# Token-id loading at start-up of a hand-synchronised transformer tower (embedding gather, chunked attention, gated feed-forward): semaphores for the two id transfers

A Trainium2 kernel in raw Bass, reviewed for correctness before it was run.

## The reference

~~~python
import numpy as np
import jax
import jax.numpy as jnp
def _softmax(x, axis=-1):
    return jax.nn.softmax(x, axis=axis)
def _gelu(x):
    return jax.nn.gelu(x, approximate=True)
def _silu(x):
    return jax.nn.silu(x)
def _sigmoid(x):
    return jax.nn.sigmoid(x)
def _layernorm(x, axis=-1, eps=1e-05):
    m = jnp.mean(x, axis=axis, keepdims=True)
    v = jnp.var(x, axis=axis, keepdims=True)
    return (x - m) / jnp.sqrt(v + eps)
def _scatter_add(tgt, idx, src, axis=0):
    return tgt.at[idx].add(src)
def _segment_sum(src, seg, n):
    return jax.ops.segment_sum(src, seg, n)
kernel_name = 'mk_lm_tower_d1_tok_ids512_r4_8cd2f6'
def setup_inputs(seed: int=0):
    np.random.seed(seed)
    _w = jnp.asarray
    def _rec_inputs():
        import jax
        import jax.numpy as jnp
        _rk = jax.random.key(seed)
        x = jax.random.randint(jax.random.fold_in(_rk, 1), (32, 256), 0, 1250, jnp.int32)
        return x
    x = _rec_inputs()
    def _L0_tok_setup():
        import jax, jax.numpy as jnp
        import numpy as np
        import math
        D_MODEL = 128
        MAX_LEN = 1250
        def _make_pe(max_len=MAX_LEN, d_model=D_MODEL):
            position = np.arange(max_len, dtype=np.float32)[:, None]
            div_term = np.exp(np.arange(0, d_model, 2, dtype=np.float32) * -(math.log(10000.0) / d_model))
            pe = np.zeros((max_len, d_model), dtype=np.float32)
            pe[:, 0::2] = np.sin(position * div_term)
            pe[:, 1::2] = np.cos(position * div_term)
            return jnp.asarray(pe)
        key = jax.random.key(seed)
        k1, _ = jax.random.split(key)
        delta_t = jax.random.randint(k1, (64, 1024), 0, MAX_LEN, dtype=jnp.int64 if jax.config.read('jax_enable_x64') else jnp.int32)
        pe = _make_pe()
        return {'delta_t': delta_t, 'pe': pe}
    _L0_tok_all = _L0_tok_setup()
    _L0_tok_in = {k: v for k, v in _L0_tok_all.items() if k in ('pe',)}
    del _L0_tok_all
    def _L0_attn_setup():
        import jax, jax.numpy as jnp
        import numpy as np
        B, S, D_IN = (8, 512, 128)
        H = 128
        GAMMA = 0.984375
        CHUNK = 2
        COUNTER = 1
        def _decay_matrix(s, gamma):
            i = jnp.arange(s)
            diff = i[:, None] - i[None, :]
            mask = diff >= 0
            Dm = jnp.where(mask, jnp.float32(gamma) ** jnp.where(mask, diff, 0).astype(jnp.float32), 0.0)
            Dm = Dm / jnp.sqrt(Dm.sum(-1))
            return Dm
        key = jax.random.key(seed)
        k1, k2 = jax.random.split(key, 2)
        x = jax.random.normal(k1, (B, S, D_IN), dtype=jnp.float32)
        W = jax.random.normal(k2, (D_IN, 3 * H), dtype=jnp.float32) * 0.02
        b = jnp.zeros((3 * H,), dtype=jnp.float32)
        return {'x': x, 'W': W, 'b': b}
    _L0_attn_all = _L0_attn_setup()
    _L0_attn_in = {k: v for k, v in _L0_attn_all.items() if k in ('W', 'b')}
    del _L0_attn_all
    def _L0_ffn_setup():
        import jax, jax.numpy as jnp
        import numpy as np
        K = 2
        key = jax.random.key(seed)
        ks = jax.random.split(key, 6)
        B, T, d, E, dff = (2, 512, 128, 8, 512)
        x = jax.random.normal(ks[0], (B, T, d), dtype=jnp.float32)
        Wg = jax.random.normal(ks[1], (d, E), dtype=jnp.float32) * 0.02
        W1 = jax.random.normal(ks[2], (E, d, dff), dtype=jnp.float32) * 0.02
        b1 = jnp.zeros((E, dff), dtype=jnp.float32)
        W2 = jax.random.normal(ks[3], (E, dff, d), dtype=jnp.float32) * 0.02
        b2 = jnp.zeros((E, d), dtype=jnp.float32)
        return {'x': x, 'Wg': Wg, 'W1': W1, 'b1': b1, 'W2': W2, 'b2': b2}
    _L0_ffn_all = _L0_ffn_setup()
    _L0_ffn_in = {k: v for k, v in _L0_ffn_all.items() if k in ('Wg', 'W1', 'b1', 'W2', 'b2')}
    del _L0_ffn_all
    return {'x': x, 'L0_tok_pe': _L0_tok_in['pe'], 'L0_attn_W': _L0_attn_in['W'], 'L0_attn_b': _L0_attn_in['b'], 'L0_ffn_Wg': _L0_ffn_in['Wg'], 'L0_ffn_W1': _L0_ffn_in['W1'], 'L0_ffn_b1': _L0_ffn_in['b1'], 'L0_ffn_W2': _L0_ffn_in['W2'], 'L0_ffn_b2': _L0_ffn_in['b2']}
def reference(x, L0_tok_pe, L0_attn_W, L0_attn_b, L0_ffn_Wg, L0_ffn_W1, L0_ffn_b1, L0_ffn_W2, L0_ffn_b2):
    import jax
    import jax.numpy as jnp
    def _L0_tok_ref(delta_t, pe):
        import jax, jax.numpy as jnp
        import numpy as np
        import math
        D_MODEL = 128
        MAX_LEN = 1250
        def _make_pe(max_len=MAX_LEN, d_model=D_MODEL):
            position = np.arange(max_len, dtype=np.float32)[:, None]
            div_term = np.exp(np.arange(0, d_model, 2, dtype=np.float32) * -(math.log(10000.0) / d_model))
            pe = np.zeros((max_len, d_model), dtype=np.float32)
            pe[:, 0::2] = np.sin(position * div_term)
            pe[:, 1::2] = np.cos(position * div_term)
            return jnp.asarray(pe)
        return pe[delta_t]
    def _L0_attn_ref(x, W, b):
        import jax, jax.numpy as jnp
        import numpy as np
        B, S, D_IN = (8, 512, 128)
        H = 128
        GAMMA = 0.984375
        CHUNK = 2
        COUNTER = 1
        def _decay_matrix(s, gamma):
            i = jnp.arange(s)
            diff = i[:, None] - i[None, :]
            mask = diff >= 0
            Dm = jnp.where(mask, jnp.float32(gamma) ** jnp.where(mask, diff, 0).astype(jnp.float32), 0.0)
            Dm = Dm / jnp.sqrt(Dm.sum(-1))
            return Dm
        Bv, s, d = x.shape
        h = W.shape[1] // 3
        Dm = _decay_matrix(s, GAMMA)
        Dsub = jax.lax.dynamic_slice(Dm, (COUNTER, COUNTER), (CHUNK, CHUNK))
        nc = s // CHUNK
        gc = jnp.float32(GAMMA) ** CHUNK
        gv = jnp.float32(GAMMA) ** (CHUNK - 1 - COUNTER)
        gq = jnp.float32(GAMMA) ** (COUNTER + 1)
        inv_sqrt_h = 1.0 / jnp.sqrt(jnp.float32(h))
        qkv = x @ W + b
        qkv = qkv.reshape(Bv, nc, CHUNK, 3 * h).transpose(1, 0, 2, 3)
        def step(state, qkv_t):
            q, k, v = jnp.split(qkv_t, 3, axis=-1)
            s_new = state * gc + jnp.einsum('bch,bcm->bhm', k, v * gv)
            att = jnp.einsum('bch,bdh->bcd', q, k) * inv_sqrt_h * Dsub
            denom = jnp.maximum(jnp.abs(att.sum(axis=1)), 1.0)
            att = att / denom[:, None, :]
            out = jnp.einsum('bcd,bdh->bch', att, v) + jnp.einsum('bch,bhm->bcm', q, state) * gq
            return (s_new, out)
        state0 = jnp.zeros((Bv, h, h), dtype=x.dtype)
        _, outs = jax.lax.scan(step, state0, qkv)
        return outs.transpose(1, 0, 2, 3).reshape(Bv, s, h)
    def _L0_ffn_ref(x, Wg, W1, b1, W2, b2):
        import jax, jax.numpy as jnp
        import numpy as np
        K = 2
        logits = jnp.einsum('btd,de->bte', x, Wg)
        probs = jax.nn.softmax(logits, axis=-1)
        top_p, _top_i = jax.lax.top_k(probs, K)
        top_p = top_p / jnp.sum(top_p, axis=-1, keepdims=True)
        b2_sum = jnp.sum(b2, axis=0)
        out = jnp.zeros_like(x)
        for i in range(K):
            w_in = x * top_p[..., i:i + 1]
            h = jax.nn.gelu(jnp.einsum('btd,edf->ebtf', w_in, W1) + b1[:, None, None, :], approximate=False)
            out = out + jnp.einsum('ebtf,efd->btd', h, W2) + b2_sum
        return out
    h = _L0_tok_ref(x, L0_tok_pe)
    h = h + _L0_attn_ref(_layernorm(h, axis=-1), L0_attn_W, L0_attn_b)
    h = h + _L0_ffn_ref(_layernorm(h, axis=-1), L0_ffn_Wg, L0_ffn_W1, L0_ffn_b1, L0_ffn_W2, L0_ffn_b2)
    return h
_drawn_inputs = setup_inputs
def setup_inputs(seed=0):
    import zlib
    import numpy as np
    out = dict(_drawn_inputs(seed))
    spreads = {'L0_attn_b': (0.0, 0.1), 'L0_ffn_b1': (0.0, 0.1), 'L0_ffn_b2': (0.0, 0.1)}
    factors = {}
    for name, (base, spread) in spreads.items():
        noise = np.random.default_rng([zlib.crc32(name.encode()), seed]).standard_normal(out[name].shape)
        drawn = base * np.exp(spread * noise) if base else spread * noise
        out[name] = jnp.asarray(drawn.astype(out[name].dtype))
    for name, factor in factors.items():
        out[name] = (out[name] * factor).astype(out[name].dtype)
    return out
~~~

## The kernel before

This version failed with a semaphore race:

~~~text
SemaphoreRace: SP (I-63) increments semaphore 114:ids_in from 16 to 32 and is not ordered after Pool (I-157)'s wait for it >= 16, which can be met by SP (I-52) (incremented it to 16) and also by this update: on hardware the wait may pass after either.
~~~

~~~python
from contextlib import ExitStack
import numpy as np
import concourse.bass as bass
from concourse import mybir
F32 = mybir.dt.float32
F32R = mybir.dt.float32r
I32 = mybir.dt.int32
ALU = mybir.AluOpType
ACT = mybir.ActivationFunctionType
AX_X = mybir.AxisListType.X
P = 128
D = 128
SEQ = 256
BLK = 512
TILES = BLK // P
SEQS = BLK // SEQ
EXPERTS = 8
CHUNKS = 32
TOPK = 2
GAMMA = 0.984375
EPS = 1e-5
LAG = 4
ZBUFS = 4
SCORE_W = 3 * P
POOL_AT = {"rstd1": 1, "rstd2": 18, "exp": 24, "ids": 9, "gather": (10, 11, 12, 13)}
DVE_AT = {"stats1": 0, "moments1": 1, "norm1": 3, "xa_lo": 5, "out": 9, "v": 10, "att0": 12, "att1": 13,
          "att2": 14, "h_mid": 16, "stats2": 17, "moments2": 18, "norm2": 20, "x_lo": 22, "top": 24, "gate": 26}
ACT_AT = {"yT": 3, "xa_hi": 4, "q": 7, "k": 8, "x_hi": 21}
PE_AT = {"xaT": 5, "q": 7, "k": 8, "yT": 9, "v": 10, "scores0": 11, "scores1": 12, "attended": 16, "xT": 22,
         "logits": 24}
ROW_B1, ROW_BQKV, ROW_B2 = 0, CHUNKS, CHUNKS + 3
ROWS = ROW_B2 + EXPERTS
def attention_factors():
    chunk = np.arange(P) // 2
    gap = chunk[None, :] - chunk[:, None]
    diag = np.where(gap > 0, GAMMA ** (2.0 * np.maximum(gap, 0)), 0.0)
    off = GAMMA ** (2.0 * (gap + P // 2))
    between = np.concatenate([diag, off, diag], axis=1)
    norm = [np.sqrt(sum(GAMMA ** k for k in range(i + 1))) for i in range(3)]
    within = np.zeros((P, P))
    for s in range(P):
        for c in range(2):
            t = 2 * (s // 2) + c
            if t >= s:
                within[s, t] = GAMMA ** (t - s) / norm[1 + s % 2] / np.sqrt(float(D))
    return between.astype(np.float32), within.astype(np.float32)
def build(nc, tok, pe, w_qkv, b_qkv, w_gate, w1, b1, w2, b2, between_d, within_d, ident_d, out, gate_d):
    blocks = tok.shape[0] * tok.shape[1] // BLK
    tok_v = tok.rearrange("b (t p) -> p (b t)", p=P)
    out_v = out.rearrange("b (t p) d -> p (b t) d", p=P)
    ctx = ExitStack()
    with ctx:
        ctx.enter_context(nc.allow_non_contiguous_dma(reason="token ids and gate weights: 4-byte elements"))
        def sb(name, shape, dt=F32):
            return ctx.enter_context(nc.sbuf_tensor(name, shape, dt))
        def sem(name):
            return ctx.enter_context(nc.semaphore(name))
        w1_raw = sb("w1_raw", [P, CHUNKS, P])
        w1_hi = sb("w1_hi", [P, CHUNKS, P], F32R)
        w1_lo = sb("w1_lo", [P, CHUNKS, P], F32R)
        w2_sb = sb("w2_sb", [P, CHUNKS, D])
        wa_raw = sb("wa_raw", [P, 3 * D + EXPERTS])
        wa_hi = sb("wa_hi", [P, 3 * D + EXPERTS], F32R)
        wa_lo = sb("wa_lo", [P, 3 * D + EXPERTS], F32R)
        between = sb("between", [P, SCORE_W])
        within = sb("within", [P, P])
        ident = sb("ident", [P, P])
        rows = sb("rows", [ROWS, P])
        cols = sb("cols", [P, ROWS])
        b2_sum = sb("b2_sum", [P, 1])
        b2_twice = sb("b2_twice", [P, 1])
        bv = sb("bv", [P, D])
        minus_half = sb("minus_half", [P, TILES])
        eps = sb("eps", [P, TILES])
        euler = sb("euler", [P, TILES, TOPK])
        ids = sb("ids", [P, blocks * TILES], I32)
        ids_now = sb("ids_now", [P, TILES], I32)
        h_tok = sb("h_tok", [P, 2, TILES, D])
        stats = sb("stats", [P, TILES, 6])
        mean_var = sb("mean_var", [P, TILES, 2])
        var_eps = sb("var_eps", [P, TILES])
        rstd = sb("rstd", [P, TILES])
        xn = sb("xn", [P, TILES, D])
        xa_hi = sb("xa_hi", [P, BLK], F32R)
        xa_lo = sb("xa_lo", [P, BLK], F32R)
        qT = sb("qT", [P, BLK])
        kT = sb("kT", [P, BLK])
        v_sb = sb("v_sb", [P, TILES, D])
        att_in = sb("att_in", [P, TILES, P])
        att = sb("att", [P, SEQS, SCORE_W])
        att_sum = sb("att_sum", [P, TILES])
        att_abs = sb("att_abs", [P, TILES])
        att_den = sb("att_den", [P, TILES])
        att_rden = sb("att_rden", [P, TILES])
        h_mid = sb("h_mid", [P, 2, TILES, D])
        x_hi = sb("x_hi", [P, 2, BLK], F32R)
        x_lo = sb("x_lo", [P, 2, BLK], F32R)
        top = sb("top", [P, TILES, 8])
        top_rel = sb("top_rel", [P, TILES, TOPK])
        top_exp = sb("top_exp", [P, TILES, TOPK])
        top_sum = sb("top_sum", [P, TILES])
        top_rsum = sb("top_rsum", [P, TILES])
        gate = sb("gate", [P, TOPK, TILES])
        gate_all = sb("gate_all", [P, 2, TOPK, BLK])
        zs = sb("zs", [P, ZBUFS, TOPK, BLK])
        g = sb("g", [P, ZBUFS, TOPK, BLK])
        s = sb("s", [P, ZBUFS, BLK])
        yT = sb("yT", [P, BLK])
        o = sb("o", [P, TILES, D])
        z = [ctx.enter_context(nc.psum_tensor(f"z{i}", [P, BLK], F32)) for i in range(ZBUFS)]
        acc = [ctx.enter_context(nc.psum_tensor(f"acc{i}", [P, BLK], F32)) for i in range(2)]
        even = ctx.enter_context(nc.psum_tensor("even", [P, BLK], F32))
        odd = ctx.enter_context(nc.psum_tensor("odd", [P, BLK], F32))
        wa_in, w1_in, w2_in, const_in, rows_in = (sem(n) for n in ("wa_in", "w1_in", "w2_in", "const_in", "rows_in"))
        wa_hi_ok, wa_lo_ok, w1_hi_ok, w1_lo_ok = (sem(n) for n in ("wa_hi_ok", "wa_lo_ok", "w1_hi_ok", "w1_lo_ok"))
        cols_psum, cols_ok, b2_ok, b2_twice_ok, pool_consts = (
            sem(n) for n in ("cols_psum", "cols_ok", "b2_ok", "b2_twice_ok", "pool_consts"))
        ids_in, ids_now_ok, rows_gathered = sem("ids_in"), sem("ids_now_ok"), sem("rows_gathered")
        ln = [{n: sem(f"ln{w}_{n}") for n in ("stats", "moments", "var_eps", "rstd", "normed")} for w in (1, 2)]
        xaT_psum, xa_hi_ok, xa_lo_ok = sem("xaT_psum"), sem("xa_hi_ok"), sem("xa_lo_ok")
        q_psum, q_ok, k_psum, k_ok, v_psum, v_ok = (
            sem(n) for n in ("q_psum", "q_ok", "k_psum", "k_ok", "v_psum", "v_ok"))
        scores, att_in_ok, att_abs_ok, att_den_ok, att_rden_ok, att_between, att_ok = (
            sem(n) for n in ("scores", "att_in_ok", "att_abs_ok", "att_den_ok", "att_rden_ok", "att_between", "att_ok"))
        attended, h_mid_ok = sem("attended"), sem("h_mid_ok")
        xT_psum, x_hi_ok, x_lo_ok = sem("xT_psum"), sem("x_hi_ok"), sem("x_lo_ok")
        logits, top_ok, top_rel_ok, top_exp_ok, top_sum_ok, top_rsum_ok, gate_ok = (
            sem(n) for n in ("logits", "top_ok", "top_rel_ok", "top_exp_ok", "top_sum_ok", "top_rsum_ok", "gate_ok"))
        gate_out, gate_in = sem("gate_out"), sem("gate_in")
        z_ok, zs_ok, g_ok, s_ok = sem("z_ok"), sem("zs_ok"), sem("g_ok"), sem("s_ok")
        mixed, yT_ok, y_psum, o_ok, stored = (sem(n) for n in ("mixed", "yT_ok", "y_psum", "o_ok", "stored"))
        def run_blocks(body_of):
            eng, body = body_of
            body(0, 0)
            with eng.Fori(0, (blocks - 4) // 2) as j:
                body(j * 2 + 1, 1)
                body(j * 2 + 2, 0)
            body(blocks - 3, 1)
            body(blocks - 2, 0, rows_left=False)
            body(blocks - 1, 1, rows_left=False, front_left=False)
        def first(b, n=1):
            return isinstance(b, int) and b < n
        block = ctx.enter_context(nc.Block())
        @block.sync
        def _(sp):
            def spread_gate(a, par):
                sp.wait_ge(gate_ok, a + 1)
                sp.dma_start(gate_d[par].rearrange("k (t p) -> p k t", p=P), gate[:]).then_inc(gate_out, 16)
                sp.wait_ge(gate_out, a * 16 + 16)
                if not first(a, 2):
                    sp.wait_ge(zs_ok, a * CHUNKS - CHUNKS)
                sp.dma_start(gate_all[:, par], gate_d[par:par + 1].broadcast_to([P, TOPK, BLK])).then_inc(gate_in, 16)
            def store(b):
                sp.wait_ge(o_ok, b + 1)
                sp.dma_start(out_v[:, bass.ds(b * TILES, TILES), :], o[:]).then_inc(stored, 16)
            sp.dma_start(ids[:, 0:TILES], tok_v[:, 0:TILES]).then_inc(ids_in, 16)
            sp.dma_start(ident[:], ident_d).then_inc(const_in, 16)
            sp.dma_start(wa_raw[:, 0:3 * D], w_qkv).then_inc(wa_in, 16)
            sp.dma_start(wa_raw[:, 3 * D:], w_gate).then_inc(wa_in, 16)
            sp.dma_start(rows[ROW_BQKV:ROW_B2, :], b_qkv.rearrange("(r d) -> r d", d=P)).then_inc(rows_in, 16)
            sp.dma_start(rows[ROW_B1:ROW_BQKV, :], b1.rearrange("e (c f) -> (e c) f", f=P)).then_inc(rows_in, 16)
            sp.dma_start(rows[ROW_B2:ROWS, :], b2).then_inc(rows_in, 16)
            sp.dma_start(bv[:], b_qkv[2 * D:3 * D].rearrange("(o d) -> o d", o=1).broadcast_to([P, D])
                         ).then_inc(const_in, 16)
            sp.dma_start(between[:], between_d).then_inc(const_in, 16)
            sp.dma_start(within[:], within_d).then_inc(const_in, 16)
            sp.dma_start(w1_raw[:].rearrange("p (e c) f -> p e (c f)", e=EXPERTS),
                         w1.rearrange("e d f -> d e f")).then_inc(w1_in, 16)
            sp.dma_start(ids[:, TILES:], tok_v[:, TILES:]).then_inc(ids_in, 16)
            sp.dma_start(w2_sb[:], w2.rearrange("e (c f) d -> f (e c) d", f=P)).then_inc(w2_in, 16)
            spread_gate(0, 0)
            def body(b, par, rows_left=True, front_left=True):
                if not first(b):
                    store(b - 1)
                if front_left:
                    spread_gate(b + 1, 1 - par)
            run_blocks((sp, body))
            store(blocks - 1)
            sp.wait_ge(stored, 16 * blocks)
        @block.gpsimd
        def _(pool):
            def take_ids(a):
                if not first(a, 2):
                    pool.wait_ge(rows_gathered, a * (16 * TILES))
                pool.tensor_copy(ids_now[:], ids[:, bass.ds(a * TILES, TILES)]).then_inc(ids_now_ok, 1)
            def await_ids(a):
                pool.wait_ge(ids_now_ok, a + 1)
                if not first(a, 2):
                    pool.wait_ge(h_mid_ok, a - 1)
            def gather(a, par, t):
                pool.indirect_dma_start(out=h_tok[:, par, t, :], out_offset=None, in_=pe,
                                        in_offset=bass.IndirectOffsetOnAxis(ap=ids_now[:, t:t + 1], axis=0)
                                        ).then_inc(rows_gathered, 16)
            def rstd_of(w, a):
                pool.wait_ge(ln[w]["moments"], a * TILES + TILES)
                pool.tensor_tensor(var_eps[:], mean_var[:, :, 1], eps[:], ALU.add).then_inc(ln[w]["var_eps"], 1)
                pool.wait_ge(ln[w]["var_eps"], a + 1)
                pool.tensor_tensor(rstd[:], var_eps[:], minus_half[:], ALU.pow).then_inc(ln[w]["rstd"], 1)
            def exps(a):
                pool.wait_ge(top_rel_ok, a + 1)
                pool.tensor_tensor(top_exp[:], euler[:], top_rel[:], ALU.pow).then_inc(top_exp_ok, 1)
            def add(b, c):
                pool.wait_ge(g_ok, b * CHUNKS + (c + 1))
                if not (first(b) and c < ZBUFS):
                    pool.wait_ge(mixed, b * CHUNKS + (c - ZBUFS + 1))
                pool.tensor_tensor(s[:, c % ZBUFS, :], g[:, c % ZBUFS, 0, :], g[:, c % ZBUFS, 1, :],
                                   ALU.add).then_inc(s_ok, 1)
            pool.memset(minus_half[:], -0.5).then_inc(pool_consts, 1)
            pool.memset(eps[:], EPS).then_inc(pool_consts, 1)
            pool.memset(euler[:], float(np.e)).then_inc(pool_consts, 1)
            pool.wait_ge(ids_in, 16)
            take_ids(0)
            await_ids(0)
            for t in range(TILES):
                gather(0, 0, t)
            rstd_of(0, 0)
            pool.wait_ge(ids_in, 32)
            pool.wait_ge(rows_gathered, 16 * TILES)
            take_ids(1)
            await_ids(1)
            for t in range(TILES):
                gather(1, 1, t)
            rstd_of(1, 0)
            exps(0)
            def body(b, par, rows_left=True, front_left=True):
                for c in range(CHUNKS):
                    if rows_left and c == POOL_AT["gather"][0]:
                        await_ids(b + 2)
                    add(b, c)
                    if rows_left and c == POOL_AT["ids"]:
                        take_ids(b + 2)
                    if front_left and c == POOL_AT["rstd1"]:
                        rstd_of(0, b + 1)
                    if rows_left and c in POOL_AT["gather"]:
                        gather(b + 2, par, POOL_AT["gather"].index(c))
                    if front_left and c == POOL_AT["rstd2"]:
                        rstd_of(1, b + 1)
                    if front_left and c == POOL_AT["exp"]:
                        exps(b + 1)
            run_blocks((pool, body))
        @block.scalar
        def _(act):
            b1_col, b_col = cols[:, ROW_B1:ROW_BQKV], cols[:, ROW_BQKV:ROW_B2]
            def round_off(dst, src, done):
                act.activation(dst, src, ACT.Copy).then_inc(done, 1)
            def xa_high(a):
                act.wait_ge(xaT_psum, a + 1)
                round_off(xa_hi[:], even[:], xa_hi_ok)
            def project(a, psum, psum_ok, dst, ok, bias):
                act.wait_ge(psum_ok, a + 1)
                act.activation(dst[:], psum[:], ACT.Identity, bias=bias).then_inc(ok, 1)
            def x_high(a, par):
                act.wait_ge(xT_psum, a + 1)
                round_off(x_hi[:, par, :], even[:], x_hi_ok)
            def y_bias(b, par):
                act.wait_ge(mixed, b * CHUNKS + CHUNKS)
                if not first(b):
                    act.wait_ge(y_psum, b)
                act.activation(yT[:], acc[par][:], ACT.Identity, bias=b2_twice[:, 0:1]).then_inc(yT_ok, 1)
            def gelus(b, c):
                act.wait_ge(zs_ok, b * CHUNKS + (c + 1))
                if not (first(b) and c < ZBUFS):
                    act.wait_ge(s_ok, b * CHUNKS + (c - ZBUFS + 1))
                act.activation(g[:, c % ZBUFS], zs[:, c % ZBUFS], ACT.Gelu,
                               bias=b1_col[:, c:c + 1]).then_inc(g_ok, 1)
            act.wait_ge(wa_in, 32)
            round_off(wa_hi[:], wa_raw[:], wa_hi_ok)
            act.wait_ge(cols_psum, 1)
            act.activation(cols[:], odd[:, 0:ROWS], ACT.Copy).then_inc(cols_ok, 1)
            act.wait_ge(cols_ok, 1)
            xa_high(0)
            act.wait_ge(w1_in, 16)
            for e in range(EXPERTS):
                part = slice(e * CHUNKS // EXPERTS, (e + 1) * CHUNKS // EXPERTS)
                round_off(w1_hi[:, part], w1_raw[:, part], w1_hi_ok)
                if e == 0:
                    project(0, odd, q_psum, qT, q_ok, b_col[:, 0:1])
                    project(0, even, k_psum, kT, k_ok, b_col[:, 1:2])
            x_high(0, 0)
            act.wait_ge(b2_twice_ok, 1)
            def body(b, par, rows_left=True, front_left=True):
                for c in range(CHUNKS):
                    gelus(b, c)
                    if c == ACT_AT["yT"] and not first(b):
                        y_bias(b - 1, 1 - par)
                    if not front_left:
                        continue
                    if c == ACT_AT["xa_hi"]:
                        xa_high(b + 1)
                    if c == ACT_AT["q"]:
                        project(b + 1, odd, q_psum, qT, q_ok, b_col[:, 0:1])
                    if c == ACT_AT["k"]:
                        project(b + 1, even, k_psum, kT, k_ok, b_col[:, 1:2])
                    if c == ACT_AT["x_hi"]:
                        x_high(b + 1, 1 - par)
            run_blocks((act, body))
            y_bias(blocks - 1, 1)
        @block.vector
        def _(dve):
            def statistics(w, a, src, ready, count):
                dve.wait_ge(ready, count)
                for t in range(TILES):
                    dve.bn_stats(stats[:, t, :], src[:, t, :]).then_inc(ln[w]["stats"], 1)
            def await_statistics(w, a):
                dve.wait_ge(ln[w]["stats"], a * TILES + TILES)
            def moments(w, a):
                for t in range(TILES):
                    dve.bn_aggr(mean_var[:, t, :], stats[:, t, :]).then_inc(ln[w]["moments"], 1)
            def normalise(w, a, src):
                dve.wait_ge(ln[w]["rstd"], a + 1)
                for t in range(TILES):
                    dve.tensor_scalar(xn[:, t, :], src[:, t, :], mean_var[:, t, 0:1], rstd[:, t:t + 1],
                                      ALU.subtract, ALU.mult).then_inc(ln[w]["normed"], 1)
            def low(dst, psum, hi, hi_ok, count, done):
                dve.wait_ge(hi_ok, count)
                dve.tensor_tensor(dst, psum, hi.bitcast(F32), ALU.subtract).then_inc(done, 1)
            def v_bias(a):
                dve.wait_ge(v_psum, a + 1)
                dve.tensor_tensor(v_sb[:], even[:].rearrange("p (t d) -> p t d", t=TILES),
                                  bv[:].rearrange("p (o d) -> p o d", o=1).broadcast_to([P, TILES, D]), ALU.add
                                  ).then_inc(v_ok, 1)
            def diagonal(n):
                at = (n % 2) * 2 * P
                return slice(at, at + P)
            def att_seq(a, r):
                bank = (odd, even)[r]
                dve.wait_ge(scores, a * SEQS + (r + 1))
                for n in (2 * r, 2 * r + 1):
                    dve.tensor_tensor_reduce(att_in[:, n, :], bank[:, diagonal(n)], within[:], 1.0, 0.0,
                                             ALU.mult, ALU.add, att_sum[:, n:n + 1]).then_inc(att_in_ok, 1)
                dve.tensor_tensor(att[:, r, :], bank[:, 0:SCORE_W], between[:], ALU.mult).then_inc(att_between, 1)
            def att_norm(a):
                dve.wait_ge(att_in_ok, a * TILES + TILES)
                dve.scalar_tensor_tensor(out=att_abs[:], in0=att_sum[:], scalar=-1.0, in1=att_sum[:],
                                         op0=ALU.mult, op1=ALU.max).then_inc(att_abs_ok, 1)
                dve.wait_ge(att_abs_ok, a + 1)
                dve.tensor_scalar(att_den[:], att_abs[:], 1.0, None, ALU.max).then_inc(att_den_ok, 1)
                dve.wait_ge(att_den_ok, a + 1)
                dve.reciprocal(att_rden[:], att_den[:]).then_inc(att_rden_ok, 1)
                dve.wait_ge(att_rden_ok, a + 1)
                for n in range(TILES):
                    here = att[:, n // 2, diagonal(n)]
                    dve.wait_ge(att_between, a * SEQS + (n // 2 + 1))
                    dve.scalar_tensor_tensor(out=here, in0=att_in[:, n, :], scalar=att_rden[:, n:n + 1], in1=here,
                                             op0=ALU.mult, op1=ALU.add).then_inc(att_ok, 1)
            def residual(a, par):
                dve.wait_ge(attended, a + 1)
                dve.tensor_tensor(h_mid[:, par], odd[:].rearrange("p (t d) -> p t d", t=TILES), h_tok[:, par],
                                  ALU.add).then_inc(h_mid_ok, 1)
            def await_logits(a):
                dve.wait_ge(logits, a + 1)
            def top_two(a):
                for t in range(TILES):
                    dve.max(top[:, t, :], odd[:, t * EXPERTS:(t + 1) * EXPERTS]).then_inc(top_ok, 1)
                dve.wait_ge(top_ok, a * TILES + TILES)
                dve.tensor_tensor(top_rel[:], top[:, :, 0:TOPK], top[:, :, 0:1].broadcast_to([P, TILES, TOPK]),
                                  ALU.subtract).then_inc(top_rel_ok, 1)
            def gates(a):
                dve.wait_ge(top_exp_ok, a + 1)
                dve.tensor_tensor(top_sum[:], top_exp[:, :, 0], top_exp[:, :, 1], ALU.add).then_inc(top_sum_ok, 1)
                dve.wait_ge(top_sum_ok, a + 1)
                dve.reciprocal(top_rsum[:], top_sum[:]).then_inc(top_rsum_ok, 1)
                dve.wait_ge(top_rsum_ok, a + 1)
                if not first(a):
                    dve.wait_ge(gate_out, a * 16)
                dve.tensor_tensor(gate[:], top_exp[:].rearrange("p t k -> p k t"),
                                  top_rsum[:].rearrange("p (o t) -> p o t", o=1).broadcast_to([P, TOPK, TILES]),
                                  ALU.mult).then_inc(gate_ok, 1)
            def finish(b, par):
                dve.wait_ge(y_psum, b + 1)
                if not first(b):
                    dve.wait_ge(stored, b * 16)
                dve.tensor_tensor(o[:], odd[:].rearrange("p (t d) -> p t d", t=TILES), h_mid[:, par],
                                  ALU.add).then_inc(o_ok, 1)
            def scale(b, par, c):
                if c == 0:
                    dve.wait_ge(gate_in, b * 16 + 16)
                dve.wait_ge(z_ok, b * CHUNKS + (c + 1))
                if not (first(b) and c < ZBUFS):
                    dve.wait_ge(g_ok, b * CHUNKS + (c - ZBUFS + 1))
                both = z[c % ZBUFS][:].rearrange("p (o n) -> p o n", o=1).broadcast_to([P, TOPK, BLK])
                dve.tensor_tensor(zs[:, c % ZBUFS], both, gate_all[:, par], ALU.mult).then_inc(zs_ok, 1)
            statistics(0, 0, h_tok[:, 0], rows_gathered, 16 * TILES)
            await_statistics(0, 0)
            moments(0, 0)
            normalise(0, 0, h_tok[:, 0])
            low(wa_lo[:], wa_raw[:], wa_hi[:], wa_hi_ok, 1, wa_lo_ok)
            dve.wait_ge(cols_ok, 1)
            dve.reduce_sum(b2_sum[:], cols[:, ROW_B2:ROWS], AX_X).then_inc(b2_ok, 1)
            dve.wait_ge(b2_ok, 1)
            dve.tensor_scalar(b2_twice[:], b2_sum[:], float(TOPK), None, ALU.mult).then_inc(b2_twice_ok, 1)
            low(xa_lo[:], even[:], xa_hi[:], xa_hi_ok, 1, xa_lo_ok)
            dve.wait_ge(const_in, 64)
            def w1_low(e):
                part = slice(e * CHUNKS // EXPERTS, (e + 1) * CHUNKS // EXPERTS)
                low(w1_lo[:, part], w1_raw[:, part], w1_hi[:, part], w1_hi_ok, e + 1, w1_lo_ok)
            v_bias(0)
            att_seq(0, 0)
            att_seq(0, 1)
            att_norm(0)
            for e in range(EXPERTS // 2):
                w1_low(e)
            residual(0, 0)
            statistics(1, 0, h_mid[:, 0], h_mid_ok, 1)
            await_statistics(1, 0)
            moments(1, 0)
            normalise(1, 0, h_mid[:, 0])
            for e in range(EXPERTS // 2, EXPERTS):
                w1_low(e)
            low(x_lo[:, 0], even[:], x_hi[:, 0], x_hi_ok, 1, x_lo_ok)
            await_logits(0)
            top_two(0)
            gates(0)
            def body(b, par, rows_left=True, front_left=True):
                a, nxt = b + 1, 1 - par
                for c in range(CHUNKS):
                    if front_left and c == DVE_AT["moments1"]:
                        await_statistics(0, a)
                    if front_left and c == DVE_AT["moments2"]:
                        await_statistics(1, a)
                    if front_left and c == DVE_AT["top"]:
                        await_logits(a)
                    scale(b, par, c)
                    if c == DVE_AT["out"] and not first(b):
                        finish(b - 1, nxt)
                    if not front_left:
                        continue
                    if c == DVE_AT["stats1"]:
                        statistics(0, a, h_tok[:, nxt], rows_gathered, a * (16 * TILES) + 16 * TILES)
                    if c == DVE_AT["moments1"]:
                        moments(0, a)
                    if c == DVE_AT["norm1"]:
                        normalise(0, a, h_tok[:, nxt])
                    if c == DVE_AT["xa_lo"]:
                        low(xa_lo[:], even[:], xa_hi[:], xa_hi_ok, a + 1, xa_lo_ok)
                    if c == DVE_AT["v"]:
                        v_bias(a)
                    if c == DVE_AT["att0"]:
                        att_seq(a, 0)
                    if c == DVE_AT["att1"]:
                        att_seq(a, 1)
                    if c == DVE_AT["att2"]:
                        att_norm(a)
                    if c == DVE_AT["h_mid"]:
                        residual(a, nxt)
                    if c == DVE_AT["stats2"]:
                        statistics(1, a, h_mid[:, nxt], h_mid_ok, a + 1)
                    if c == DVE_AT["moments2"]:
                        moments(1, a)
                    if c == DVE_AT["norm2"]:
                        normalise(1, a, h_mid[:, nxt])
                    if c == DVE_AT["x_lo"]:
                        low(x_lo[:, nxt], even[:], x_hi[:, nxt], x_hi_ok, a + 1, x_lo_ok)
                    if c == DVE_AT["top"]:
                        top_two(a)
                    if c == DVE_AT["gate"]:
                        gates(a)
            run_blocks((dve, body))
            finish(blocks - 1, 1)
        @block.tensor
        def _(te):
            def passes(psum, w_hi, w_lo, m_hi, m_lo):
                te.matmul(psum, w_hi, m_hi, start=True, stop=False)
                te.matmul(psum, w_hi, m_lo, start=False, stop=False)
                return te.matmul(psum, w_lo, m_hi, start=False, stop=True)
            def turn(a, normed, bank, bank_free, free_count, done):
                if free_count is not None:
                    te.wait_ge(bank_free, free_count)
                te.wait_ge(normed, a * TILES + TILES)
                for t in range(TILES):
                    tr = te.transpose(bank[:, t * P:(t + 1) * P], xn[:, t, :], ident[:])
                tr.then_inc(done, 1)
            def xa_turn(a):
                turn(a, ln[0]["normed"], even, x_lo_ok, None if first(a) else a, xaT_psum)
            def query(a):
                te.wait_ge(xa_lo_ok, a + 1)
                if not first(a):
                    te.wait_ge(top_rel_ok, a)
                passes(odd[:], wa_hi[:, 0:D], wa_lo[:, 0:D], xa_hi[:], xa_lo[:]).then_inc(q_psum, 1)
            def key(a):
                passes(even[:], wa_hi[:, D:2 * D], wa_lo[:, D:2 * D], xa_hi[:], xa_lo[:]).then_inc(k_psum, 1)
            def y_turn(b):
                te.wait_ge(yT_ok, b + 1)
                for t in range(TILES):
                    tr = te.transpose(odd[:, t * P:(t + 1) * P], yT[:, t * P:(t + 1) * P], ident[:])
                tr.then_inc(y_psum, 1)
            def value(a):
                te.wait_ge(k_ok, a + 1)
                for t in range(TILES):
                    tok_t = slice(t * P, (t + 1) * P)
                    mm = passes(even[:, tok_t], xa_hi[:, tok_t], xa_lo[:, tok_t], wa_hi[:, 2 * D:3 * D],
                                wa_lo[:, 2 * D:3 * D])
                mm.then_inc(v_psum, 1)
            def score(a, r):
                if r == 0:
                    te.wait_ge(q_ok, a + 1)
                    te.wait_ge(k_ok, a + 1)
                    if not first(a):
                        te.wait_ge(o_ok, a - 1)
                else:
                    te.wait_ge(v_ok, a + 1)
                bank, at = (odd, even)[r], r * SEQ
                te.matmul(bank[:, 0:2 * P], kT[:, at:at + P], qT[:, at:at + 2 * P], start=True, stop=True)
                te.matmul(bank[:, 2 * P:3 * P], kT[:, at + P:at + 2 * P], qT[:, at + P:at + 2 * P],
                          start=True, stop=True).then_inc(scores, 1)
            def attend(a):
                te.wait_ge(v_ok, a + 1)
                te.wait_ge(att_ok, a * TILES + TILES)
                for r in range(SEQS):
                    at, t0 = r * SEQ, 2 * r
                    te.matmul(odd[:, at:at + P], att[:, r, 0:P], v_sb[:, t0, :], start=True, stop=True)
                    te.matmul(odd[:, at + P:at + 2 * P], att[:, r, P:2 * P], v_sb[:, t0, :], start=True, stop=False)
                    mm = te.matmul(odd[:, at + P:at + 2 * P], att[:, r, 2 * P:3 * P], v_sb[:, t0 + 1, :],
                                   start=False, stop=True)
                mm.then_inc(attended, 1)
            def x_turn(a):
                turn(a, ln[1]["normed"], even, None, None, xT_psum)
            def logit(a, par):
                te.wait_ge(x_lo_ok, a + 1)
                for t in range(TILES):
                    tok_t = slice(t * P, (t + 1) * P)
                    mm = passes(odd[:, t * EXPERTS:(t + 1) * EXPERTS], x_hi[:, par, tok_t], x_lo[:, par, tok_t],
                                wa_hi[:, 3 * D:], wa_lo[:, 3 * D:])
                mm.then_inc(logits, 1)
            def hidden(b, par, c):
                if not (first(b) and c < ZBUFS):
                    te.wait_ge(zs_ok, b * CHUNKS + (c - ZBUFS + 1))
                passes(z[c % ZBUFS][:], w1_hi[:, c, :], w1_lo[:, c, :], x_hi[:, par], x_lo[:, par]).then_inc(z_ok, 1)
            def mix(b, par, c):
                te.wait_ge(s_ok, b * CHUNKS + (c + 1))
                if c == 0 and not first(b, 2):
                    te.wait_ge(yT_ok, b - 1)
                te.matmul(acc[par][:], w2_sb[:, c, :], s[:, c % ZBUFS, :], start=c == 0, stop=c == CHUNKS - 1
                          ).then_inc(mixed, 1)
            te.wait_ge(const_in, 64)
            te.wait_ge(rows_in, 48)
            te.transpose(odd[:, 0:ROWS], rows[:], ident[0:ROWS, 0:ROWS]).then_inc(cols_psum, 1)
            xa_turn(0)
            te.wait_ge(wa_lo_ok, 1)
            te.wait_ge(cols_ok, 1)
            query(0)
            key(0)
            value(0)
            score(0, 0)
            score(0, 1)
            attend(0)
            x_turn(0)
            logit(0, 0)
            te.wait_ge(w1_lo_ok, EXPERTS)
            te.wait_ge(w2_in, 16)
            def body(b, par, rows_left=True, front_left=True):
                a, nxt = b + 1, 1 - par
                for c in range(CHUNKS):
                    hidden(b, par, c)
                    if c >= LAG:
                        mix(b, par, c - LAG)
                    elif not first(b):
                        mix(b - 1, nxt, CHUNKS + c - LAG)
                    if c == PE_AT["yT"] and not first(b):
                        y_turn(b - 1)
                    if not front_left:
                        continue
                    if c == PE_AT["xaT"]:
                        xa_turn(a)
                    if c == PE_AT["q"]:
                        query(a)
                    if c == PE_AT["k"]:
                        key(a)
                    if c == PE_AT["v"]:
                        value(a)
                    if c == PE_AT["scores0"]:
                        score(a, 0)
                    if c == PE_AT["scores1"]:
                        score(a, 1)
                    if c == PE_AT["attended"]:
                        attend(a)
                    if c == PE_AT["xT"]:
                        x_turn(a)
                    if c == PE_AT["logits"]:
                        logit(a, nxt)
            run_blocks((te, body))
            for c in range(CHUNKS - LAG, CHUNKS):
                mix(blocks - 1, 1, c)
            y_turn(blocks - 1)
_INS = ["x", "L0_tok_pe", "L0_attn_W", "L0_attn_b", "L0_ffn_Wg", "L0_ffn_W1", "L0_ffn_b1", "L0_ffn_W2", "L0_ffn_b2"]
def kernel(**inputs):
    import concourse.bacc as bacc
    from concourse.bass_utils import run_bass_kernel_spmd
    nc = bacc.Bacc("TRN2", target_bir_lowering=False, num_devices=1)
    arrays = {f"in_{n}": np.ascontiguousarray(inputs[n]) for n in _INS}
    between, within = attention_factors()
    arrays.update(const_between=between, const_within=within, const_ident=np.eye(P, dtype=np.float32))
    args = [nc.dram_tensor(n, a.shape, mybir.dt.from_np(a.dtype), kind="ExternalInput").ap() for n, a in arrays.items()]
    shape = (*inputs["x"].shape, D)
    out = nc.dram_tensor("out_h", shape, F32, kind="ExternalOutput").ap()
    gate_d = nc.dram_tensor("gate_by_token", (2, TOPK, BLK), F32, kind="Internal").ap()
    build(nc, *args, out, gate_d)
    r = run_bass_kernel_spmd(nc, [arrays], core_ids=[0])
    return r.results[0]["out_h"]
~~~

## The change

The token ids arrive in two transfers, a small one for block 0 so that gathering can begin at once, and a larger one for the remaining blocks. Each transfer now has its own semaphore: Pool waits on `first_ids_in` before it takes the ids of block 0, and on `ids_in` before it takes those of block 1. Neither wait can then be satisfied by the other transfer, and the early start is kept. The five-engine pipeline over the 16 blocks is unchanged.

~~~diff
--- before.py
+++ after.py
@@ -114,9 +114,9 @@
         wa_in, w1_in, w2_in, const_in, rows_in = (sem(n) for n in ("wa_in", "w1_in", "w2_in", "const_in", "rows_in"))
         wa_hi_ok, wa_lo_ok, w1_hi_ok, w1_lo_ok = (sem(n) for n in ("wa_hi_ok", "wa_lo_ok", "w1_hi_ok", "w1_lo_ok"))
         cols_psum, cols_ok, b2_ok, b2_twice_ok, pool_consts = (
             sem(n) for n in ("cols_psum", "cols_ok", "b2_ok", "b2_twice_ok", "pool_consts"))
-        ids_in, ids_now_ok, rows_gathered = sem("ids_in"), sem("ids_now_ok"), sem("rows_gathered")
+        first_ids_in, ids_in, ids_now_ok, rows_gathered = sem("first_ids_in"), sem("ids_in"), sem("ids_now_ok"), sem("rows_gathered")
         ln = [{n: sem(f"ln{w}_{n}") for n in ("stats", "moments", "var_eps", "rstd", "normed")} for w in (1, 2)]
         xaT_psum, xa_hi_ok, xa_lo_ok = sem("xaT_psum"), sem("xa_hi_ok"), sem("xa_lo_ok")
         q_psum, q_ok, k_psum, k_ok, v_psum, v_ok = (
             sem(n) for n in ("q_psum", "q_ok", "k_psum", "k_ok", "v_psum", "v_ok"))
@@ -152,9 +152,9 @@
                 sp.dma_start(gate_all[:, par], gate_d[par:par + 1].broadcast_to([P, TOPK, BLK])).then_inc(gate_in, 16)
             def store(b):
                 sp.wait_ge(o_ok, b + 1)
                 sp.dma_start(out_v[:, bass.ds(b * TILES, TILES), :], o[:]).then_inc(stored, 16)
-            sp.dma_start(ids[:, 0:TILES], tok_v[:, 0:TILES]).then_inc(ids_in, 16)
+            sp.dma_start(ids[:, 0:TILES], tok_v[:, 0:TILES]).then_inc(first_ids_in, 16)
             sp.dma_start(ident[:], ident_d).then_inc(const_in, 16)
             sp.dma_start(wa_raw[:, 0:3 * D], w_qkv).then_inc(wa_in, 16)
             sp.dma_start(wa_raw[:, 3 * D:], w_gate).then_inc(wa_in, 16)
             sp.dma_start(rows[ROW_BQKV:ROW_B2, :], b_qkv.rearrange("(r d) -> r d", d=P)).then_inc(rows_in, 16)
@@ -207,15 +207,15 @@
                                    ALU.add).then_inc(s_ok, 1)
             pool.memset(minus_half[:], -0.5).then_inc(pool_consts, 1)
             pool.memset(eps[:], EPS).then_inc(pool_consts, 1)
             pool.memset(euler[:], float(np.e)).then_inc(pool_consts, 1)
-            pool.wait_ge(ids_in, 16)
+            pool.wait_ge(first_ids_in, 16)
             take_ids(0)
             await_ids(0)
             for t in range(TILES):
                 gather(0, 0, t)
             rstd_of(0, 0)
-            pool.wait_ge(ids_in, 32)
+            pool.wait_ge(ids_in, 16)
             pool.wait_ge(rows_gathered, 16 * TILES)
             take_ids(1)
             await_ids(1)
             for t in range(TILES):
~~~

## The check

The check is the build for the chip, then a run in the instruction-level simulator with its race detector on. The run must end, and the outputs must be finite and agree with the reference within bounds. The ways it can end:

A. it passes
B. a data race: two accesses to the same memory (SBUF, PSUM or DRAM) that nothing orders, a PSUM bank conflict among them
C. a semaphore race: a wait that different increments can meet, or an increment or clear that is not ordered with a wait and can change what the wait sees
D. deadlock or hang: instructions wait on each other for ever, whether the build finds the cycle, the simulator stops, or the run times out
E. NaN or inf turns up in an output or on the way
F. wrong values: finite, but they differ from the reference by more than the check allows
G. a read of memory that was never written or still holds another tile's data, or an access out of bounds
H. the build refuses the kernel: no space, an operand or instruction that the hardware rules do not allow, or a check of the builder such as low-precision accumulation
I. the chip stops the program with an error

## The review, before the run

**The change.** `first_ids_in` gets one increment of 16 and one wait for 16. `ids_in` likewise has one DMA and one `pool.wait_ge(ids_in, 16)`. The two transfers write disjoint columns, `ids[:, 0:TILES]` and `ids[:, TILES:]`, and `take_ids(0)` reads only the first four. The reported race is closed.

**Other DMA semaphores.**
- `const_in` (4 DMAs, wait 64), `rows_in` (3, 48) and `wa_in` (2, 32) are awaited only at their totals.
- `rows_gathered`: the gathers of block b+2 follow Pool's `rstd_of(0, b + 1)`. That needs DVE's moments, which follow DVE's own wait on the semaphore, so no increment overtakes a wait.
- `gate_out`, `gate_in`, `stored`: each new DMA follows `gate_ok` or `o_ok`, which DVE raises after its wait on the previous count.

**Trips.** With 16 blocks, `Fori(0, 6)` covers 1..12 and 13, 14, 15 follow. Parities match.

**SBUF reuse.**
- The `zs`, `g`, `s` and `z` rings each wait for the reader of chunk c-4.
- `h_tok` waits `h_mid_ok >= a-1`.
- `gate_all` waits `zs_ok >= a*32-32`.
- `ids_now` waits for the earlier gathers.
- `xn`, `mean_var` and `rstd` are ordered through the `rstd`, `x_hi_ok` and `xa_hi_ok` chains.
- The Pool constants have no wait of their own, but `ids_now_ok` comes from a later Pool instruction.

**Capacity.** SBUF use is about 155 KiB per partition. PSUM use is 4+2+2 = 8 banks.

**PSUM `even`.** xaT, k, v, scores1 and xT are separated by `xa_lo_ok`, `k_ok`, `v_ok`, `att_ok` and `x_lo_ok`. Safe.

**PSUM `acc`.** `mix(b, 0)` waits `yT_ok >= b-1`. Safe.

**PSUM `odd`: least trust.** In body b >= 1 that still has a front (a = b+1), TensorE uses it up to c=11 in this order:
1. c=7: `query(a)` writes it, after `top_rel_ok >= a`.
2. c=9: `y_turn(b - 1)` transposes `yT` into it.
3. c=11: `score(a, 0)` waits `q_ok`, `k_ok` and `o_ok >= a-1`, then writes it.

ScalarE reads the query result with `project(b + 1, odd, q_psum, qT, ...)`, placed after `gelus(b, 7)`. So `y_turn` must come after `q_ok >= a+1`, but its only wait is `te.wait_ge(yT_ok, b + 1)`, here `yT_ok >= b`. ScalarE raises that count in `y_bias(b-1)` at its own c=3, four chunks before the projection.

An indirect order has to come from the other waits TensorE has passed at c=9:
- `hidden(b, 9)` waits `zs_ok >= 32b+6`, that is DVE's `scale(b, 5)`, which needs only gelu 1.
- `mix(b, 5)` waits `s_ok >= 32b+6`, that is Pool's `add(b, 5)`, which needs gelu 5.
- `key(a)` at c=8 has no wait.

TensorE therefore knows ScalarE finished gelu 5, while the projection stands after gelu 7. The mix chain would cover it only once gelu 8 is known, at c=12. The `q_ok` wait at c=11 comes after the overwrite.

The transposes can overwrite the query projection before ScalarE has read it, and the two engines can be in the same bank at once. The Trainium skill's "PSUM — Partial Sum Buffer" says such pairs collide without hardware arbitration, so software must guard them. The timing is close too, since ScalarE runs only about two chunks behind TensorE.

Block 0 has no `y_turn`, so start-up and body 0 are clean. The conflict first appears in body 1, later than the `ids_in` report of the previous version, which may have hidden it. Adding `te.wait_ge(q_ok, b + 2)` to the c=9 call in bodies with a front would close it without a cycle: ScalarE reaches the projection needing only z(7) and the query.

**Deadlock.** The c=3 to c=26 hand-offs were followed across engines and no cycle was found.

**Numerics.** The three-pass hi/lo float32r split, the bias rows and the `2*sum(b2)` term match the reference in form.

A 6%, B 82%, C 5%, D 2%, E 0.5%, F 3%, G 0.5%, H 0.5%, I 0.5%

Forecast: B

## The result

The version failed with a data race.

~~~text
PsumBankConflict: PSUM bank conflict (core 0): Activation READ(odd) and the earlier PE WRITE(odd) both use PSUM bank 7, partitions 0-31, and nothing orders them: the earlier instruction is PE instruction #275 and engine Activation is only synchronized with PE instructions through #260. Two engines may not access one 2048-byte PSUM bank within the same 32-partition quadrant at the same time, reads included and whether or not their bytes overlap (here partitions 0-127 on PE and 0-127 on Activation): the bank is one single-ported RAM per partition and the hardware does not arbitrate. On trn2 the NEFF runs to completion and NRT reports TRAINIUM_NC_ERROR_TYPE_PSUM_COLLISION (NRT_EXEC_COMPLETED_WITH_ERR, code 1004), a colliding read can return corrupted data and a colliding Activation or DVE write is mostly dropped; measured for every pairing of a PE write, an Activation read or write and a DVE read or write in one block, clean across quadrants and across banks. Order the two with a semaphore wait, or put them on different banks. (neuron-cc's scheduler fences such pairs, in a pass concourse does not run; Tile serializes the accesses to each PSUM bank.)
Prior Instruction I-3593 :  PE Matmult out=[dt.float32@odd_set+384:[[512, 128], [1, 128]]] in=[dt.float32@ident_set:[[128, 128], [1, 128]], dt.float32@yT_set+384:[[512, 128], [1, 128]]] start_tensor_calc=True stop_tensor_calc=True is_transpose=True tile_size=(128, 128) tile_position=(0, 0)  update:S[y_psum]++1
Current Instruction I-1262 : ACT Activation wait:S[q_psum]>=R[Activation_tmp_1242] out=[dt.float32@qT_set:[[512, 128], [1, 512]]] in=[dt.float32@odd_set:[[512, 128], [1, 512]], dt.float32@cols_set+32:[[43, 128], [1, 1]], 1, 0] func=ActivationFunctionType.Identity  update:S[q_ok]++1
~~~

## The repair

A later version passed the same check. Against the failing version:

~~~diff
--- before.py
+++ after.py
@@ -479,7 +479,8 @@
                 passes(odd[:], wa_hi[:, 0:D], wa_lo[:, 0:D], xa_hi[:], xa_lo[:]).then_inc(q_psum, 1)
             def key(a):
                 passes(even[:], wa_hi[:, D:2 * D], wa_lo[:, D:2 * D], xa_hi[:], xa_lo[:]).then_inc(k_psum, 1)
-            def y_turn(b):
+            def y_turn(b, bank_read, count):
+                te.wait_ge(bank_read, count)
                 te.wait_ge(yT_ok, b + 1)
                 for t in range(TILES):
                     tr = te.transpose(odd[:, t * P:(t + 1) * P], yT[:, t * P:(t + 1) * P], ident[:])
@@ -557,7 +558,10 @@
                     elif not first(b):
                         mix(b - 1, nxt, CHUNKS + c - LAG)
                     if c == PE_AT["yT"] and not first(b):
-                        y_turn(b - 1)
+                        if front_left:
+                            y_turn(b - 1, q_ok, a + 1)
+                        else:
+                            y_turn(b - 1, top_rel_ok, b + 1)
                     if not front_left:
                         continue
                     if c == PE_AT["xaT"]:
@@ -581,7 +585,7 @@
             run_blocks((te, body))
             for c in range(CHUNKS - LAG, CHUNKS):
                 mix(blocks - 1, 1, c)
-            y_turn(blocks - 1)
+            y_turn(blocks - 1, o_ok, blocks - 1)
 _INS = ["x", "L0_tok_pe", "L0_attn_W", "L0_attn_b", "L0_ffn_Wg", "L0_ffn_W1", "L0_ffn_b1", "L0_ffn_W2", "L0_ffn_b2"]
 def kernel(**inputs):
     import concourse.bacc as bacc
~~~

## Why

**The fault.** PSUM tensor `odd` holds the query projection between two steps of TensorE's body. At c == 7 `query(a)` writes it. ScalarE reads it with `project(b + 1, odd, q_psum, qT, q_ok, b_col[:, 0:1])`, which stands after `gelus(b, 7)`. At c == 9 TensorE reuses the bank through `y_turn(b - 1)`, whose only wait is `te.wait_ge(yT_ok, b + 1)`. ScalarE raises that count in `y_bias` at its own c == 3, before the projection. So the wait says nothing about whether the projection has been read. TensorE first waits on `q_ok` in `score(a, 0)` at c == 11, after the transposes.

**No detour orders them.** At c == 9 TensorE has passed `hidden(b, 9)`, which waits for `zs_ok` from `scale(b, 5)`; that scale needs gelu 1. It has also passed `mix(b, 5)`, which waits for `s_ok` from `add(b, 5)`; that add needs gelu 5. The projection follows gelu 7.

**Placing the message.** Count TensorE's matmuls and transposes from 1.
- Start-up: 1 + 4 + 3 + 3 + 12 + 4 + 6 + 4 + 12 = 49.
- Body 0: 96 in `hidden`, 28 in `mix` and 48 for the next block's front, 172 in all. The running total is 221.
- Body 1 through the query: 8 chunks of 4, plus 4 in `xa_turn`, plus 3. That is 39, so the query's last pass is #260. It increments `q_psum`.
- Then two more chunks (8), `key` (3) and the four transposes of `y_turn(0)`. The last transpose is #275.

Both numbers agree with the tool. The reported write is the transpose to `odd_set+384`, which increments `y_psum`. ScalarE is synchronised only through #260, because the latest TensorE instruction its waits cover is the one awaited through `q_psum`. This is body 1, the first body to run `y_turn`, and the read is the projection for block 2.

**What the change did.** The split of `ids_in` has nothing to do with this fault. The lines above are the same in the version before, which was reported first for its semaphore race. In this run that race is not the reported failure.

**The repair.** `y_turn(b - 1, q_ok, a + 1)` is the cure. `project(a)` raises `q_ok` to a + 1 when its read of `odd` is done, so the transposes now follow the read. This is real ordering, not a silenced report. It closes no cycle, because ScalarE reaches the projection on work that TensorE issues before c == 9. The repaired version passed.

The other two calls do not touch the reported pair.
- The last body has no projection. `y_turn(b - 1, top_rel_ok, b + 1)` waits for DVE's `top_two(15)`, which DVE runs in body 14. `hidden(15, 9)` already waits for `scale(15, 5)`, later in DVE's order.
- The final `y_turn(blocks - 1, o_ok, blocks - 1)` waits for `finish(14)`, at c == 9 of DVE's last body. `hidden(15, 31)` already waits for `scale(15, 27)`, which comes after it.

By this reading both waits only state an order that already held. A version with the `q_ok` wait alone was not run.

**Not settled.** The run stopped at the bank conflict, so whether the output would also have been wrong is not shown. If the transposes finish first, as in the reported order, ScalarE takes transposed output of block 0 as the query of block 2.

## On a chip

Yes, it could do harm: the PSUM page of the Trainium skill reports that a TensorE write and a ScalarE read overlapping in one bank and quadrant end the run with status 1004 and mostly give the reader wrong data. Even without an overlap in time, the code lets the transposes overwrite the query projection before `project` reads it, which would give a wrong `qT`. This rests on that page and on the code; nothing was run on a chip.

## The review in hindsight

The forecast was right, in letter and in place. The deciding step was to list TensorE's successive uses of `odd` and ask, for the c == 9 transposes, which wait covers the previous reader. It then worked out the indirect chains in numbers: "TensorE therefore knows ScalarE finished gelu 5, while the projection stands after gelu 7." That ruled out an accidental order through `zs_ok` or `s_ok`. It also named body 1 as the first conflict, which the tool's #260 and #275 confirm, and its proposed wait on `q_ok` for `b + 2` is the repair's `a + 1`.

Two statements were looser than the rest. "ScalarE runs only about two chunks behind TensorE" is an estimate that no line gives. "needing only z(7) and the query" leaves out that `gelus(b, 7)` also waits on `s_ok`, hence on `add(b, 3)` and on mixes through `mix(b - 1, 31)`. TensorE issues those at c <= 3, so the no-cycle conclusion stands.

## What to carry to other kernels

When several stages take turns in one PSUM bank, list the uses in the writer's program order, and for each new write find the wait that covers the last reader of the previous content. A wait for the new data's source is not by itself such a wait, even when the same engine raises it: compare where in that engine's order the increment and the read stand. Where an order seems to come through other semaphores, count which increment has really been seen at that point. A detector's first report can leave other unordered pairs in the same code to be found, so a repair of that one pair calls for a fresh check of the rest.
